# Scratch choice for the first-node test in the edge-list validation and record-building section on the Vector engine

A Trainium2 kernel in raw Bass, reviewed for correctness before it was run.

## The reference

~~~python
import numpy as np
import jax
import jax.numpy as jnp
def _softmax(x, axis=-1):
    return jax.nn.softmax(x, axis=axis)
def _gelu(x):
    return jax.nn.gelu(x, approximate=True)
def _silu(x):
    return jax.nn.silu(x)
def _sigmoid(x):
    return jax.nn.sigmoid(x)
def _layernorm(x, axis=-1, eps=1e-05):
    m = jnp.mean(x, axis=axis, keepdims=True)
    v = jnp.var(x, axis=axis, keepdims=True)
    return (x - m) / jnp.sqrt(v + eps)
def _scatter_add(tgt, idx, src, axis=0):
    return tgt.at[idx].add(src)
def _segment_sum(src, seg, n):
    return jax.ops.segment_sum(src, seg, n)
kernel_name = 'mk_gnn_resnorm_d1_gnn_r64_036fb8'
def setup_inputs(seed: int=0):
    np.random.seed(seed)
    _w = jnp.asarray
    def _rec_inputs():
        import jax
        import jax.numpy as jnp
        _gk = jax.random.key(seed)
        x = -0.0002117 + 1 * jax.random.normal(jax.random.fold_in(_gk, 1), (50000, 512), jnp.float32)
        _s = jax.random.randint(jax.random.fold_in(_gk, 2), (6250,), 0, 50000, jnp.int32)
        _d = jax.random.randint(jax.random.fold_in(_gk, 3), (6250,), 0, 50000, jnp.int32)
        _loop = jnp.arange(50000, dtype=jnp.int32)
        src = jnp.concatenate([_s, _d, _loop])
        dst = jnp.concatenate([_d, _s, _loop])
        _o = jnp.argsort(dst, stable=True)
        src = src[_o]
        dst = dst[_o]
        return (x, src, dst)
    x, src, dst = _rec_inputs()
    def _L0_gnn_setup():
        import jax, jax.numpy as jnp
        import numpy as np
        N_NODES = 50000
        N_EDGES = 1500000
        D = 512
        LN_EPS = 1e-05
        def _layer_norm(x, gamma, beta):
            mu = jnp.mean(x, axis=-1, keepdims=True)
            var = jnp.mean(jnp.square(x - mu), axis=-1, keepdims=True)
            return (x - mu) * jax.lax.rsqrt(var + LN_EPS) * gamma + beta
        key = jax.random.key(seed)
        ks = jax.random.split(key, 8)
        scale = 1.0 / np.sqrt(D)
        return {'node_feature': jax.random.normal(ks[0], (N_NODES, D), dtype=jnp.float32), 'edge_index': jax.random.randint(ks[1], (2, N_EDGES), 0, N_NODES, dtype=jnp.int32), 'W_l': jax.random.uniform(ks[2], (D, D), jnp.float32, -scale, scale), 'b_l': jnp.zeros((D,), jnp.float32), 'W_r': jax.random.uniform(ks[3], (D, D), jnp.float32, -scale, scale), 'gamma': jnp.ones((D,), jnp.float32), 'beta': jnp.zeros((D,), jnp.float32)}
    _L0_gnn_all = _L0_gnn_setup()
    _L0_gnn_in = {k: v for k, v in _L0_gnn_all.items() if k in ('W_l', 'b_l', 'W_r', 'gamma', 'beta')}
    del _L0_gnn_all
    return {'x': x, 'src': src, 'dst': dst, 'L0_gnn_W_l': _L0_gnn_in['W_l'], 'L0_gnn_b_l': _L0_gnn_in['b_l'], 'L0_gnn_W_r': _L0_gnn_in['W_r'], 'L0_gnn_gamma': _L0_gnn_in['gamma'], 'L0_gnn_beta': _L0_gnn_in['beta']}
def reference(x, src, dst, L0_gnn_W_l, L0_gnn_b_l, L0_gnn_W_r, L0_gnn_gamma, L0_gnn_beta):
    import jax
    import jax.numpy as jnp
    def _L0_gnn_ref(node_feature, edge_index, W_l, b_l, W_r, gamma, beta):
        import jax, jax.numpy as jnp
        import numpy as np
        N_NODES = 50000
        N_EDGES = 1500000
        D = 512
        LN_EPS = 1e-05
        def _layer_norm(x, gamma, beta):
            mu = jnp.mean(x, axis=-1, keepdims=True)
            var = jnp.mean(jnp.square(x - mu), axis=-1, keepdims=True)
            return (x - mu) * jax.lax.rsqrt(var + LN_EPS) * gamma + beta
        n = node_feature.shape[0]
        residual = node_feature
        h = _layer_norm(node_feature, gamma, beta)
        src, dst = (edge_index[0], edge_index[1])
        summed = jax.ops.segment_sum(h[src], dst, num_segments=n)
        cnt = jax.ops.segment_sum(jnp.ones((src.shape[0],), h.dtype), dst, num_segments=n)
        mean = summed / jnp.maximum(cnt, 1.0)[:, None]
        out = mean @ W_l.T + b_l + h @ W_r.T
        out = jax.nn.relu(out)
        return out + residual
    edge_index = jnp.stack([src, dst])
    x = _layernorm(x + _L0_gnn_ref(x, edge_index, L0_gnn_W_l, L0_gnn_b_l, L0_gnn_W_r, L0_gnn_gamma, L0_gnn_beta), axis=-1)
    return x
_drawn_inputs = setup_inputs
def setup_inputs(seed=0):
    import zlib
    import numpy as np
    out = dict(_drawn_inputs(seed))
    spreads = {'L0_gnn_b_l': (0.0, 0.1), 'L0_gnn_gamma': (1.0, 0.2), 'L0_gnn_beta': (0.0, 0.28)}
    factors = {}
    for name, (base, spread) in spreads.items():
        noise = np.random.default_rng([zlib.crc32(name.encode()), seed]).standard_normal(out[name].shape)
        drawn = base * np.exp(spread * noise) if base else spread * noise
        out[name] = jnp.asarray(drawn.astype(out[name].dtype))
    for name, factor in factors.items():
        out[name] = (out[name] * factor).astype(out[name].dtype)
    return out
~~~

## The kernel before

This version failed with a data race:

~~~text
RaceCondition: Single-core race (core 0)
WRITE(sums) without proper synchronization with prior op READ(sums) which is DVE instruction #17, but this WRITE is only synchronized with DVE instructions through #16.
Prior Instruction I-2022 : DVE TensorTensor wait:S[dve_setup_chain]>=8 out=[dt.float32@v_sum_set:[[1, 1], [1, 1]]] in=[dt.float32@v_sum_set:[[1, 1], [1, 1]], dt.float32@sums_set+4112:[[6168, 1], [1, 1]]] op=AluOpType.add  update:S[violations]++1
Current Instruction I-2025 : DVE TensorTensor out=[dt.float32@sums_set+4112:[[6168, 125], [1, 500]]] in=[dt.int32@e_prev_set:[[500, 125], [1, 500]], dt.int32@sums_set+2056:[[6168, 125], [1, 500]]] op=AluOpType.is_equal  update:S[dve_setup_chain]++1
~~~

Parts that the change does not touch are left out, as marked.

~~~python
import concourse.bass as bass
from concourse import mybir
from contextlib import ExitStack
LANES = 128
PAIR = 2
UNROLL = 6
WINDOW = 128
STRIDE = 120
RUN = WINDOW - STRIDE + 1
FAR = 1 << 20
class Step:
    def __init__(self, at, total, reg=None):
        self.at, self.total, self.reg = at, total, reg
    def plus(self, k):
        return Step(self.at + k, self.total, self.reg)
    def exists(self):
        return self.reg is not None or 0 <= self.at < self.total
    def times(self, m, k):
        if self.reg is None:
            return m * self.at + k
        return self.reg * (m * UNROLL) + (m * self.at + k)
    def slot(self, n):
# ... lines 23 to 37 left out
def gnn_kernel(nc, x, src, dst, w_l, b_l, w_r, gamma, beta, out):
    f32, f32r, i32 = mybir.dt.float32, mybir.dt.float32r, mybir.dt.int32
    ALU, ACT, AX = mybir.AluOpType, mybir.ActivationFunctionType, mybir.AxisListType
    N, D = x.shape
    E = src.shape[0]
    KC = D // LANES
    EPS = 1e-5
    GROUP = PAIR * LANES
    NG = -(-N // GROUP)
    P = max(p for p in range(1, LANES + 1) if E % p == 0)
    C = E // P
    MORE = max(E - N, 0)
    NA = max(-(-MORE // (PAIR * STRIDE)), 1)
    ROWS = NA * PAIR * STRIDE + WINDOW
    BODIES = NG // UNROLL
    PER_BODY = -(-C // BODIES)
    QUOTA = [PER_BODY * (u + 1) // UNROLL - PER_BODY * u // UNROLL for u in range(UNROLL)]
    CPAD = PER_BODY * -(-NG // UNROLL)
    SUMW = D + 4
    NT = -(-N // LANES)
    SROWS = LANES * -(-(N + LANES) // LANES)
    STATW = D + 2
    assert C <= D
    dense = nc.dram_tensor("dense_edges", (ROWS, 3), i32, kind="Internal").ap()
    sums = nc.dram_tensor("pass_b_sums", (N, STATW), f32, kind="Internal").ap()
    table = nc.dram_tensor("sum_table", (SROWS, SUMW), f32, kind="Internal").ap()
    ctx = ExitStack()
    with ctx:
        def sb(name, shape, dt=f32):
            return ctx.enter_context(nc.sbuf_tensor(name, shape, dt))
        def sem(name):
            return ctx.enter_context(nc.semaphore(name))
# ... lines 70 to 75 left out
        X = sb("x_rows", [LANES, UNROLL, PAIR, D])
        G = sb("src_rows", [LANES, 2, PAIR, D])
        ZX = sb("z_rows", [LANES, 2, PAIR, D])
        ZG = sb("z_src", [LANES, 2, PAIR, D])
        XT = sb("z_T", [LANES, 2, PAIR, D])
        T = sb("sums", [LANES, UNROLL, PAIR, STATW])
        XH, XL = sb("z_T_hi", [LANES, 2, PAIR, D], f32r), sb("z_T_lo", [LANES, 2, PAIR, D], f32r)
        SH, SL = sb("mean_T_hi", [LANES, D], f32r), sb("mean_T_lo", [LANES, D], f32r)
        Y = sb("y_rows", [LANES, 2, PAIR, D])
        O = sb("out_rows", [LANES, 2, PAIR, D])
        SEL = sb("same_dst", [LANES, 2, PAIR, LANES])
        DB = sb("dst_wide", [LANES, 2, PAIR, LANES])
# ... lines 88 to 92 left out
        IDX = sb("edge_idx", [LANES, UNROLL, PAIR, 3], i32)
        NID = sb("node_idx", [LANES, UNROLL, PAIR], i32)
        DCF = sb("dst_f", [LANES, UNROLL, PAIR])
        CNT, RC = sb("count", [LANES, 2, PAIR]), sb("rcount", [LANES, 2, PAIR])
# ... lines 97 to 99 left out
        def copy_of_list(i):
            return T[0:P, 2 + i // PAIR, i % PAIR, 0:C]
        e_d, e_s, e_next = (copy_of_list(i).bitcast(i32) for i in range(3))
        e_prev, e_run, e_no = (sb(name, [P, C], i32) for name in ("e_prev", "e_run", "e_no"))
        f_a, f_b, f_v, f_nl = (copy_of_list(i) for i in range(4, 8))
        v_sum = sb("v_sum", [P, 1])
        flag = sb("flag", [1, 1], i32)
        REC = sb("records", [P, CPAD, 4], i32)
        STG = sb("rec_stage", [P, UNROLL, max(QUOTA), 4], i32)
# ... lines 109 to 113 left out
        PT = [ctx.enter_context(nc.psum_tensor(f"pT{t}", [LANES, D], f32)) for t in range(PAIR)]
        PS = [ctx.enter_context(nc.psum_tensor(f"pS{t}", [LANES, D], f32)) for t in range(PAIR)]
        PL = [ctx.enter_context(nc.psum_tensor(f"pL{t}", [LANES, D], f32)) for t in range(PAIR)]
        PR = [ctx.enter_context(nc.psum_tensor(f"pR{t}", [LANES, D], f32)) for t in range(PAIR)]
        PZ = [PL, PR]
        W_BANKS = (PS + PL, PR + PT[::-1])
# ... lines 120 to 123 left out
        s_bias, s_setup = sem("bias_psum"), sem("setup_done")
        s_chain, s_viol, s_flagp, s_flag = sem("dve_setup_chain"), sem("violations"), sem("flag_psum"), sem("flag_set")
        s_passed = sem("waits_passed")
        s_tail, s_pool0 = sem("tail_written"), sem("pool_setup_chain")
# ... lines 128 to 186 left out
        EDGE_DVE, EDGE_ACT, EDGE_PE = 17, 2, 2
        T_DVE, T_ACT, T_PE = 16, 5, 2
# ... lines 189 to 201 left out
        def _(sp):
            sp.dma_start(e_d[:, :], dst.rearrange("(p c) -> p c", c=C)).then_inc(s_edges, 16)
            sp.dma_start(e_s[:, :], src.rearrange("(p c) -> p c", c=C)).then_inc(s_edges, 16)
            sp.wait_ge(s_pad, 1)
# ... lines 206 to 222 left out
                if s.plus(-UNROLL).exists():
                    sp.wait_ge(b_y, s.plus(-UNROLL).times(PAIR, PAIR))
                sp.dma_start(X[:, s.slot(UNROLL), :, :], node_rows(x, s)).then_inc(b_ld[s.slot(UNROLL)], 16)
            def b_store_sums(s):
                sp.wait_ge(b_t, s.times(PAIR, PAIR))
                if s.at == NG - 1:
                    sp.wait_ge(b_ts[s.plus(-1).slot(2)], s.plus(-1).turn(2, 16, 16))
                sp.dma_start(node_rows(sums, s), T[:, s.slot(2), :, :]).then_inc(b_ts[s.slot(2)], 16)
            def b_store(s):
                sp.wait_ge(b_out, s.times(PAIR, PAIR))
                if s.at == NG - 1:
                    sp.wait_ge(b_st[s.plus(-1).slot(2)], s.plus(-1).turn(2, 16, 16))
                sp.dma_start(node_rows(out, s), O[:, s.slot(2), :, :]).then_inc(b_st[s.slot(2)], 16)
            def a_load(n):
                old = n.plus(-UNROLL)
                if old.exists():
                    for done in (a_gx, a_gg, a_gt):
                        wait_alone(sp, done[n.slot(UNROLL)], n.turn(UNROLL, 16 * PAIR))
                    wait_alone(sp, a_prep, old.times(1, 1))
                for t, rows in enumerate(windows(n)):
                    sp.dma_start(IDX[:, n.slot(UNROLL), t, :], rows).then_inc(a_idx[n.slot(UNROLL)], 16)
            def step_b(s):
                if s.plus(5).exists():
                    b_load(s.plus(5))
                if s.plus(-2).exists():
                    b_store(s.plus(-2))
                if s.exists():
                    b_store_sums(s)
                if s.at == NG - 2 and s.reg is None:
                    sp.wait_ge(s_tail, 16)
                    for u in range(UNROLL):
                        sp.wait_ge(b_sc[u], 16 * QUOTA[u] * len([i for i in range(u, NG, UNROLL) if scatters(i)]))
                    for n in range(min(5, NA)):
                        a_load(Step(n, NA))
            def step_a(s):
                n = s.plus(5)
                if n.exists() and (s.reg is not None or s.at >= 0):
                    a_load(n)
            def fast():
                sp.wait_ge(s_pool0, 2)
                sp.dma_start(dense[MORE:ROWS, :].rearrange("(a r) c -> a (r c)", a=1),
                             tail_rec[0:1, :]).then_inc(s_tail, 16)
                run_steps(sp, NG, 5, 2, step_b)
                run_steps(sp, NA, 5, 2, step_a)
                for i in range(2):
                    sp.wait_ge(a_st[i], 16 * PAIR * len(range(i, NA, 2)))
            def general():
                sp.wait_ge(s_setup, 1)
                sp.wait_ge(s_pool0, 2)
                zero = S2[:, :]
                with sp.Fori(0, SROWS // LANES) as i:
                    sp.dma_start(table[bass.ds(i * LANES, LANES), :], zero).then_inc(g_zero, 16)
                sp.wait_ge(g_zero, 16 * (SROWS // LANES))
                with sp.Fori(0, C) as k:
                    sp.dma_start(IDX[0:P, 0, 0, 0:1],
                                 src[bass.ds(k * P, P)].rearrange("(p c) -> p c", c=1)).then_inc(g_ld, 16)
                    sp.dma_start(IDX[0:P, 0, 0, 1:2],
                                 dst[bass.ds(k * P, P)].rearrange("(p c) -> p c", c=1)).then_inc(g_ld, 16)
                    wait_alone(sp, g_add, k * 16 + 16)
                def tile(i, base):
                    sp.dma_start(X[:, 0, 0, :], x[base, :]).then_inc(g_in, 16)
                    sp.dma_start(S2[:, :], table[base, :]).then_inc(g_in, 16)
                    sp.wait_ge(g_act, TILE_ACT(i, 5))
                    sp.dma_start(out[base, :], O[:, 0, 0, :]).then_inc(g_st, 16)
                    wait_alone(sp, g_st, i * 16 + 16)
                with sp.Fori(0, NT - 1) as i:
                    tile(i, bass.ds(i * LANES, LANES))
                tile(NT - 1, slice(N - LANES, N))
            when_fast(sp, fast, general)
        @block.gpsimd
        def _(pool):
            pool.memset(ident[:, :], 0.0).then_inc(s_id0, 1)
            pool.memset(ones[:, :], 1.0)
            pool.memset(earlier[:, :], 1.0).then_inc(s_id0, 1)
            pool.wait_ge(s_id0, 2)
            pool.affine_select(out=ident[:, :], in_=ident[:, :], compare_op=ALU.not_equal, fill=1.0,
                               base=0, pattern=[[-1, LANES]], channel_multiplier=1)
            pool.affine_select(out=earlier[:, :], in_=earlier[:, :], compare_op=ALU.is_gt, fill=0.0,
                               base=0, pattern=[[-1, LANES]], channel_multiplier=1)
            pool.iota(e_no[:, :], pattern=[[1, C]], base=0, channel_multiplier=C)
            pool.iota(IDX[:, 0, 0, 0:1], pattern=[[0, 1]], base=0, channel_multiplier=1).then_inc(s_const, 1)
            pool.memset(tail_rec[:, :], FAR)
            pool.memset(STG[:, :, :, :], 0).then_inc(s_pool0, 1)
            pool.memset(S2[:, :], 0.0).then_inc(s_pool0, 1)
            pool.wait_ge(s_viol, 2)
            pool.memset(T[:, 2:, :, :], 0.0).then_inc(s_pool0, 1)
            def b_scatter(s):
                q, u = QUOTA[s.slot(UNROLL)], s.slot(UNROLL)
                if not q or s.reg is None and not scatters(s.at):
                    return
                col = s.turn(UNROLL, PER_BODY, sum(QUOTA[:u]))
                if s.plus(-UNROLL).exists():
                    pool.wait_ge(b_sc[u], s.turn(UNROLL, 16 * q))
                cols = slice(col, col + q) if s.reg is None else bass.ds(col, q)
                pool.tensor_copy(STG[:, u, 0:q, :], REC[:, cols, :]).then_inc(b_stage, 1)
                wait_alone(pool, b_stage, s.times(1, 1))
                for j in range(q):
                    pool.indirect_dma_start(
                        out=dense[:, :], out_offset=bass.IndirectOffsetOnAxis(ap=STG[:, u, j, 3:4], axis=0),
                        in_=STG[:, u, j, 0:3], in_offset=None,
                        bounds_check=ROWS - 1, oob_is_err=False).then_inc(b_sc[u], 16)
            def step_b(s):
                if s.exists():
                    b_scatter(s)
                n = s.plus(1)
                if n.exists():
                    for t in range(PAIR):
                        pool.wait_ge(b_hi, n.times(PAIR, t + 1))
                        if s.plus(-1).exists():
                            pool.wait_ge(b_z, s.plus(-1).times(PAIR, t + 1))
                        pool.tensor_tensor(XL[:, n.slot(2), t, :], XT[:, n.slot(2), t, :],
                                           XH[:, n.slot(2), t, :].bitcast(f32), ALU.subtract).then_inc(b_lo, 1)
            def gather(to, rows, idx, done):
                pool.indirect_dma_start(out=to, out_offset=None, in_=rows,
                                        in_offset=bass.IndirectOffsetOnAxis(ap=idx, axis=0),
                                        bounds_check=N - 1, oob_is_err=False).then_inc(done, 16)
            def gather_rows(n):
                q = n.slot(UNROLL)
                pool.wait_ge(a_idx[q], n.turn(UNROLL, 16 * PAIR, 16 * PAIR))
                if n.plus(-UNROLL).exists():
                    wait_alone(pool, a_y, n.plus(-UNROLL).times(PAIR, PAIR))
                for t in range(PAIR):
                    gather(X[:, q, t, :], x[:, :], IDX[:, q, t, 1:2], a_gx[q])
            def gather_sources(n):
                q = n.slot(UNROLL)
                if n.plus(-2).exists():
                    wait_alone(pool, a_zg, n.plus(-2).times(PAIR, PAIR))
                for t in range(PAIR):
                    gather(G[:, n.slot(2), t, :], x[:, :], IDX[:, q, t, 0:1], a_gg[q])
            def gather_sums(n):
                q = n.slot(UNROLL)
                if n.plus(-UNROLL).exists():
                    wait_alone(pool, a_t1, n.plus(-UNROLL).times(PAIR, PAIR))
                for t in range(PAIR):
                    gather(T[:, q, t, :], sums[:, :], IDX[:, q, t, 1:2], a_gt[q])
            EARLY = min(2, NA)
            def step_a(s):
                n, y = s.plus(4), s.plus(-2)
                if n.exists() and (s.reg is not None or n.at >= EARLY):
                    gather_rows(n)
                    gather_sums(n)
                if y.exists():
                    for t in range(PAIR):
                        wait_alone(pool, a_out, y.times(PAIR, t + 1))
                        pool.indirect_dma_start(
                            out=out[:, :], out_offset=bass.IndirectOffsetOnAxis(ap=NID[:, y.slot(UNROLL), t:t + 1], axis=0),
                            in_=O[:, y.slot(2), t, :], in_offset=None,
                            bounds_check=N - 1, oob_is_err=False).then_inc(a_st[y.slot(2)], 16)
                if n.exists() and (s.reg is not None or n.at >= EARLY):
                    gather_sources(n)
            def fast():
                pool.wait_ge(s_viol, 2)
                run_steps(pool, NG, 5, 2, step_b)
                for n in range(EARLY):
                    wait_alone(pool, a_idx[n], 16 * PAIR)
                    gather_sources(Step(n, NA))
                wait_alone(pool, b_y, NG * PAIR)
                for n in range(EARLY):
                    gather_rows(Step(n, NA))
                b_done(pool)
                for n in range(EARLY):
                    gather_sums(Step(n, NA))
                run_steps(pool, NA, 5, 2, step_a)
            def general():
                pool.wait_ge(g_setup, 1)
                with pool.Fori(0, C) as k:
                    wait_alone(pool, g_ld, k * 32 + 32)
                    gather(G[0:P, 0, 0, :], x[:, :], IDX[0:P, 0, 0, 0:1], g_gat)
                    wait_alone(pool, g_dve, CHUNK_DVE(k, EDGE_DVE))
                    pool.indirect_dma_start(
                        out=table[:, :], out_offset=bass.IndirectOffsetOnAxis(ap=NID[0:P, 0, 0:1], axis=0),
                        in_=S2[0:P, :], in_offset=None, bounds_check=SROWS - 1, oob_is_err=True,
                        compute_op=ALU.add).then_inc(g_add, 16)
            when_fast(pool, fast, general)
        @block.vector
        def _(dve):
            v = nc.vector
            links = [0]
            def link(ins):
                links[0] += 1
                ins.then_inc(s_chain, 1)
                dve.wait_ge(s_chain, links[0])
            v.memset(e_next[:, :], N)
            v.memset(e_prev[:, :], -1)
            v.memset(e_run[:, :], N).then_inc(s_pad, 1)
            v.memset(eps1[:, :], EPS)
            v.memset(eps4[:, :], EPS / 4)
            v.memset(REC[:, :, :], FAR)
            dve.wait_ge(s_edges, 16 * 8)
            dve.wait_ge(s_const, 1)
            link(v.tensor_tensor(f_a[:, :], e_next[:, :], e_d[:, :], ALU.subtract))
            v.tensor_scalar(f_nl[:, :], f_a[:, :], 0.0, None, ALU.is_equal)
            link(v.tensor_tensor(f_b[:, :], e_s[:, :], e_d[:, :], ALU.is_equal))
            link(v.scalar_tensor_tensor(out=f_b[:, :], in0=f_a[:, :], scalar=1.0, in1=f_b[:, :],
                                        op0=ALU.is_equal, op1=ALU.mult))
            v.tensor_tensor(f_v[:, :], e_run[:, :], e_d[:, :], ALU.is_equal)
            link(v.tensor_tensor(f_b[:, :], f_b[:, :], f_nl[:, :], ALU.add))
            link(v.tensor_tensor(f_v[:, :], f_v[:, :], f_b[:, :], ALU.subtract))
            link(v.reduce_sum(v_sum[:, :], f_v[:, :], AX.X))
            link(v.tensor_scalar(v_sum[:, :], v_sum[:, :], float(C), None, ALU.add))
            link(v.tensor_scalar(f_a[0:1, 0:1], e_d[0:1, 0:1], 0.0, None, ALU.not_equal))
            v.tensor_tensor(v_sum[0:1, :], v_sum[0:1, :], f_a[0:1, 0:1], ALU.add).then_inc(s_viol, 1)
            v.tensor_copy(REC[:, 0:C, 0], e_s[:, :])
            v.tensor_copy(REC[:, 0:C, 1], e_d[:, :])
            link(v.tensor_tensor(f_a[:, :], e_prev[:, :], e_d[:, :], ALU.is_equal))
            link(v.tensor_scalar(f_a[:, :], f_a[:, :], float(FAR), None, ALU.mult))
            link(v.tensor_tensor(REC[:, 0:C, 2], f_a[:, :], e_d[:, :], ALU.add))
            link(v.tensor_scalar(f_nl[:, :], f_nl[:, :], float(-FAR), float(FAR), ALU.mult, ALU.add))
            link(v.tensor_tensor(f_a[:, :], e_no[:, :], e_d[:, :], ALU.subtract))
            link(v.tensor_tensor(REC[:, 0:C, 3], f_a[:, :], f_nl[:, :], ALU.add))
            v.tensor_copy(lane_no[:, :], IDX[:, 0, 0, 0:1]).then_inc(s_viol, 1)
            dve.wait_ge(s_viol, 2)
            for t in range(PAIR):
                link(v.tensor_scalar(slot_far[:, t:t + 1], lane_no[:, :], float(STRIDE), float(FAR),
                                     ALU.is_ge, ALU.mult))
            dve.wait_ge(s_flagp, 1)
            v.tensor_copy(flag[:, :], PT[0][0:1, 0:1]).then_inc(s_flag, 1)
            dve.wait_ge(s_small, 48)
            v.tensor_scalar(gcol[:, :], gcol[:, :], 0.5, None, ALU.mult)
            for k in range(KC):
                v.tensor_copy(bwide[:, k, :], wide(bcol[:, k:k + 1], LANES)).then_inc(s_half, 1)
            def low_parts(banks, hi, lo, hi_ready, done, n=0):
                for k, bank in enumerate(banks):
                    dve.wait_ge(hi_ready, n + k + 1)
                    v.scalar_tensor_tensor(out=lo[:, k, :], in0=bank[:, :], scalar=gcol[:, k:k + 1],
                                           in1=hi[:, k, :].bitcast(f32), op0=ALU.mult,
                                           op1=ALU.subtract).then_inc(done, 1)
            dve.wait_ge(s_half, KC)
            low_parts(W_BANKS[0], ws_hi, ws_lo, s_whi, s_wlo)
            low_parts(W_BANKS[1], wl_hi, wl_lo, s_whi, s_wlo, KC)
            dve.wait_ge(s_bias, 1)
            v.tensor_scalar(bias_s[:, :], PS[0][:, :], 0.5, None, ALU.mult).then_inc(s_setup, 1)
            def reciprocal(st, s, sd_ready, done):
                wait_alone(dve, sd_ready, s.times(1, 1))
                return v.reciprocal(st[3][:, s.slot(st[6]), :], st[2][:, s.slot(2), :]).then_inc(done, 1)
            def minus_mean(st, s, rs_done, done):
                dve.wait_ge(rs_done, s.times(1, 1))
                v.scalar_tensor_tensor(out=st[4][:, s.slot(st[6]), :], in0=st[1][:, s.slot(2), :, 0], scalar=-1.0,
                                       in1=st[3][:, s.slot(st[6]), :], op0=ALU.mult, op1=ALU.mult).then_inc(done, 1)
            def y_stats(s, t, y_done, bn_done):
                dve.wait_ge(y_done, s.times(PAIR, t + 1))
                v.bn_stats(ys[0][:, s.slot(2), t, :], Y[:, s.slot(2), t, :]).then_inc(bn_done, 1)
            def y_aggr(s, t, bn_done, var_done):
                wait_alone(dve, bn_done, s.times(PAIR, t + 1))
                v.bn_aggr(ys[1][:, s.slot(2), t, :], ys[0][:, s.slot(2), t, :]).then_inc(var_done, 1)
            def step_b(s):
                n, e = s.plus(3), s.plus(-1)
                slot = s.slot(2)
                def total(t):
                    dve.wait_ge(b_z, s.times(PAIR, t + 1))
                    if s.plus(-2).exists() and t == 0:
                        dve.wait_ge(b_ts[slot], s.turn(2, 16))
                    v.tensor_tensor(T[:, slot, t, 0:D], PZ[slot][t][:, :], bias_s[:, :], ALU.add).then_inc(b_t, 1)
                def rectified(t):
                    if s.plus(-2).exists():
                        dve.wait_ge(b_out, s.plus(-2).times(PAIR, t + 1))
                    dve.wait_ge(b_t, s.times(PAIR, t + 1))
                    v.scalar_tensor_tensor(out=Y[:, slot, t, :], in0=T[:, slot, t, 0:D], scalar=0.0,
                                           in1=X[:, s.slot(UNROLL), t, :], op0=ALU.max, op1=ALU.add).then_inc(b_y, 1)
                def x_stats(t):
                    if t == 0:
                        dve.wait_ge(b_ld[n.slot(UNROLL)], n.turn(UNROLL, 16, 16))
                        if s.plus(1).exists():
                            dve.wait_ge(b_zn, s.plus(1).times(PAIR, PAIR))
                    v.bn_stats(xs[0][:, n.slot(2), t, :], X[:, n.slot(UNROLL), t, :]).then_inc(b_bn, 1)
                if s.exists():
                    total(0)
                if e.exists():
                    reciprocal(ys, e, b_ysd, b_yrs)
                if s.exists():
                    v.tensor_scalar(T[:, slot, :, D:STATW], xs[5][:, s.slot(UNROLL), :, :], -1.0, None,
                                    ALU.mult)
                    rectified(0)
                if e.exists():
                    minus_mean(ys, e, b_yrs, b_ynm)
                if s.exists():
                    total(1)
                if n.exists():
                    x_stats(0)
                if s.exists():
                    rectified(1)
                if n.exists():
                    x_stats(1)
                if s.exists():
                    y_stats(s, 0, b_y, b_ybn)
                if n.exists():
                    for t in range(PAIR):
                        wait_alone(dve, b_bn, n.times(PAIR, t + 1))
                        v.bn_aggr(xs[1][:, n.slot(2), t, :], xs[0][:, n.slot(2), t, :]).then_inc(b_var, 1)
                if s.exists():
                    y_stats(s, 1, b_y, b_ybn)
                if n.exists():
                    reciprocal(xs, n, b_sd, b_rs)
                if s.exists():
                    y_aggr(s, 0, b_ybn, b_yvar)
                if n.exists():
                    minus_mean(xs, n, b_rs, b_nm)
                if s.exists():
                    y_aggr(s, 1, b_ybn, b_yvar)
            def step_a(s):
                e, m, n, g = s.plus(-1), s.plus(1), s.plus(2), s.plus(3)
                slot, q = s.slot(2), s.slot(UNROLL)
                def total(t):
                    if t == 0:
                        dve.wait_ge(a_gt[q], s.turn(UNROLL, 16 * PAIR, 16 * PAIR))
                        dve.wait_ge(a_rc, s.times(1, 1))
                    dve.wait_ge(a_z, s.times(PAIR, t + 1))
                    if s.plus(-2).exists():
                        dve.wait_ge(a_out, s.plus(-2).times(PAIR, t + 1))
                    v.scalar_tensor_tensor(out=Y[:, slot, t, :], in0=PZ[slot][t][:, :], scalar=RC[:, slot, t:t + 1],
                                           in1=T[:, q, t, 0:D], op0=ALU.mult, op1=ALU.add).then_inc(a_t1, 1)
                def rectified(t):
                    dve.wait_ge(a_t1, s.times(PAIR, t + 1))
                    v.scalar_tensor_tensor(out=Y[:, slot, t, :], in0=Y[:, slot, t, :], scalar=0.0,
                                           in1=X[:, q, t, :], op0=ALU.max, op1=ALU.add).then_inc(a_y, 1)
                def same_dst(t):
                    if s.exists():
                        dve.wait_ge(a_U, s.times(PAIR, PAIR))
                    dve.wait_ge(a_D, n.times(PAIR, t + 1))
                    v.tensor_scalar(SEL[:, n.slot(2), t, :], PT[t][:, 0:LANES], DCF[:, n.slot(UNROLL), t:t + 1],
                                    None, ALU.is_equal).then_inc(a_sel, 1)
                def dst_wide():
                    r = g.slot(UNROLL)
                    if m.exists():
                        dve.wait_ge(a_D, m.times(PAIR, PAIR))
                    dve.wait_ge(a_idx[r], g.turn(UNROLL, 16 * PAIR, 16 * PAIR))
                    for t in range(PAIR):
                        v.tensor_copy(DB[:, g.slot(2), t, :], wide(IDX[:, r, t, 1:2], LANES))
                    v.tensor_copy(DCF[:, r, :], IDX[:, r, :, 1])
                    old = g.plus(-UNROLL)
                    if old.exists():
                        dve.wait_ge(a_st[old.slot(2)], old.turn(2, 16 * PAIR, 16 * PAIR))
                    v.tensor_tensor(NID[:, r, :], IDX[:, r, :, 2], slot_far[:, :], ALU.add).then_inc(a_prep, 1)
                def low_part(t):
                    dve.wait_ge(a_hi, m.times(PAIR, t + 1))
                    if e.exists():
                        dve.wait_ge(a_z, e.times(PAIR, t + 1))
                    v.tensor_tensor(XL[:, m.slot(2), t, :], PS[t][:, :], XH[:, m.slot(2), t, :].bitcast(f32),
                                    ALU.subtract).then_inc(a_lo, 1)
                def source_stats(t):
                    if t == 0:
                        dve.wait_ge(a_gg[g.slot(UNROLL)], g.turn(UNROLL, 16 * PAIR, 16 * PAIR))
                        if m.exists():
                            dve.wait_ge(a_zg, m.times(PAIR, PAIR))
                    v.bn_stats(gs[0][:, g.slot(2), t, :], G[:, g.slot(2), t, :]).then_inc(a_bn, 1)
                def source_aggr(t):
                    wait_alone(dve, a_bn, g.times(PAIR, t + 1))
                    v.bn_aggr(gs[1][:, g.slot(2), t, :], gs[0][:, g.slot(2), t, :]).then_inc(a_var, 1)
                if s.exists():
                    total(0)
                if e.exists():
                    reciprocal(ys, e, a_ysd, a_yrs)
                if n.exists():
                    reciprocal(gs, n, a_sd, a_rs)
                if m.exists():
                    dve.wait_ge(a_cnt, m.times(1, 1))
                    v.tensor_scalar(CNT[:, m.slot(2), :], CNT[:, m.slot(2), :], 1.0, None, ALU.add).then_inc(a_cnt1, 1)
                if e.exists():
                    minus_mean(ys, e, a_yrs, a_ynm)
                if n.exists():
                    minus_mean(gs, n, a_rs, a_nm)
                    for t in range(PAIR):
                        same_dst(t)
                if g.exists():
                    dst_wide()
                if s.exists():
                    rectified(0)
                if m.exists():
                    low_part(0)
                if s.exists():
                    total(1)
                if m.exists():
                    low_part(1)
                if s.exists():
                    rectified(1)
                if m.exists():
                    dve.wait_ge(a_cnt1, m.times(1, 1))
                    v.reciprocal(RC[:, m.slot(2), :], CNT[:, m.slot(2), :]).then_inc(a_rc, 1)
                if g.exists():
                    source_stats(0)
                if n.exists():
                    dve.wait_ge(a_sel, n.times(PAIR, PAIR))
                    v.reduce_sum(CNT[:, n.slot(2), :], SEL[:, n.slot(2), :, :], AX.X).then_inc(a_cnt, 1)
                if s.exists():
                    y_stats(s, 0, a_y, a_ybn)
                if g.exists():
                    source_stats(1)
                    source_aggr(0)
                if s.exists():
                    y_stats(s, 1, a_y, a_ybn)
                if g.exists():
                    source_aggr(1)
                if s.exists():
                    y_aggr(s, 0, a_ybn, a_yvar)
                if s.exists():
                    y_aggr(s, 1, a_ybn, a_yvar)
            def fast():
                run_steps(dve, NG, 5, 2, step_b)
                dve.wait_ge(b_out, NG * PAIR)
                run_steps(dve, NA, 5, 2, step_a)
            def general():
                def count(at):
# ... lines 625 to 634 left out
                with dve.Fori(0, C) as k:
# ... lines 636 to 652 left out
                    then(v.tensor_scalar(CNT[0:P, 0, 0:1], CNT[0:P, 0, 0:1], 0.0, None, ALU.is_gt))
                    then(v.tensor_scalar(RC[0:P, 0, 0:1], lane_no[0:P, :], float(N), None, ALU.add))
                    then(v.tensor_tensor(RC[0:P, 0, 0:1], RC[0:P, 0, 0:1], DCF[0:P, 0, 0:1], ALU.subtract))
                    then(v.tensor_tensor(RC[0:P, 0, 0:1], RC[0:P, 0, 0:1], CNT[0:P, 0, 0:1], ALU.mult))
                    then(v.tensor_tensor(NID[0:P, 0, 0:1], RC[0:P, 0, 0:1], DCF[0:P, 0, 0:1], ALU.add))
                    dve.wait_ge(g_pe, CHUNK_PE(k, 2))
                    then(v.tensor_copy(S2[0:P, 0:D], PL[0][0:P, :]))
                    then(v.memset(SEL[0:P, 0, 1, 0:P], 0.0))
                    assert seen[0] == EDGE_DVE
                def tile(i):
# ... lines 663 to 678 left out
                    dve.wait_ge(g_pe, TILE_PE(i, 2))
                    then(v.tensor_tensor(Y[:, 0, 0, :], PL[0][:, :], bias_r[:, :], ALU.add))
                    then(v.scalar_tensor_tensor(out=Y[:, 0, 0, :], in0=bias_l[:, :], scalar=CNT[:, 0, 1:2],
                                                in1=Y[:, 0, 0, :], op0=ALU.mult, op1=ALU.add))
                    then(v.scalar_tensor_tensor(out=Y[:, 0, 0, :], in0=Y[:, 0, 0, :], scalar=0.0,
                                                in1=X[:, 0, 0, :], op0=ALU.max, op1=ALU.add))
                    then(v.bn_stats(ys[0][:, 0, 0, :], Y[:, 0, 0, :]))
                    then(v.bn_aggr(ys[1][:, 0, 0, :], ys[0][:, 0, 0, :]))
# ... lines 687 to 806 left out
        def _(pe):
# ... lines 808 to 819 left out
            pe.wait_ge(s_const, 1)
            pe.wait_ge(s_viol, 1)
            m_.matmul(PT[0][0:1, 0:1], v_sum[:, :], ones[0:P, 0:1], start=True, stop=True).then_inc(s_flagp, 1)
            def bias_row(bank, raw, stop=False):
                for k in range(KC):
# ... lines 825 to 932 left out
_INS = ["x", "src", "dst", "L0_gnn_W_l", "L0_gnn_b_l", "L0_gnn_W_r", "L0_gnn_gamma", "L0_gnn_beta"]
def kernel(**inputs):
# ... lines 935 to 940 left out
    for name in _INS:
        a = _np.ascontiguousarray(inputs[name])
        arrays[f"in_{name}"] = a
        args.append(nc.dram_tensor(f"in_{name}", a.shape, _mybir.dt.from_np(a.dtype), kind="ExternalInput").ap())
    shape = arrays["in_x"].shape
    result = nc.dram_tensor("result", shape, _mybir.dt.float32, kind="ExternalOutput").ap()
# ... lines 947 to 950 left out
~~~

## The change

The setup section checks that the sorted edge list has the shape the fast path needs, then builds the compact edge records. The last term of the check, whether the first destination is node 0, needs one scratch element. The change puts that element in `f_b`, which is finished by then, instead of `f_a`, which the record building soon rewrites. The aim is to remove the reported write-after-read conflict without adding a wait to the chain.

~~~diff
--- before.py
+++ after.py
@@ -419,10 +419,10 @@
             link(v.tensor_tensor(f_b[:, :], f_b[:, :], f_nl[:, :], ALU.add))
             link(v.tensor_tensor(f_v[:, :], f_v[:, :], f_b[:, :], ALU.subtract))
             link(v.reduce_sum(v_sum[:, :], f_v[:, :], AX.X))
             link(v.tensor_scalar(v_sum[:, :], v_sum[:, :], float(C), None, ALU.add))
-            link(v.tensor_scalar(f_a[0:1, 0:1], e_d[0:1, 0:1], 0.0, None, ALU.not_equal))
-            v.tensor_tensor(v_sum[0:1, :], v_sum[0:1, :], f_a[0:1, 0:1], ALU.add).then_inc(s_viol, 1)
+            link(v.tensor_scalar(f_b[0:1, 0:1], e_d[0:1, 0:1], 0.0, None, ALU.not_equal))
+            v.tensor_tensor(v_sum[0:1, :], v_sum[0:1, :], f_b[0:1, 0:1], ALU.add).then_inc(s_viol, 1)
             v.tensor_copy(REC[:, 0:C, 0], e_s[:, :])
             v.tensor_copy(REC[:, 0:C, 1], e_d[:, :])
             link(v.tensor_tensor(f_a[:, :], e_prev[:, :], e_d[:, :], ALU.is_equal))
             link(v.tensor_scalar(f_a[:, :], f_a[:, :], float(FAR), None, ALU.mult))
~~~

## The check

The check is the build for the chip, then a run in the instruction-level simulator with its race detector on. The run must end, and the outputs must be finite and agree with the reference within bounds. The ways it can end:

A. it passes
B. a data race: two accesses to the same memory (SBUF, PSUM or DRAM) that nothing orders, a PSUM bank conflict among them
C. a semaphore race: a wait that different increments can meet, or an increment or clear that is not ordered with a wait and can change what the wait sees
D. deadlock or hang: instructions wait on each other for ever, whether the build finds the cycle, the simulator stops, or the run times out
E. NaN or inf turns up in an output or on the way
F. wrong values: finite, but they differ from the reference by more than the check allows
G. a read of memory that was never written or still holds another tile's data, or an access out of bounds
H. the build refuses the kernel: no space, an operand or instruction that the hardware rules do not allow, or a check of the builder such as low-precision accumulation
I. the chip stops the program with an error

## The review, before the run

**The reported conflict.** By count, the Vector instructions are six memsets (#1–#6), `f_a` (#7), and so on to the `not_equal` (#16). The `v_sum[0:1, :]` add is #17, the two REC copies are #18 and #19, and the `is_equal` into `f_a` is #20. The eighth `link` waits on #16, so nothing before #20 waited for #17. With the change #17 reads `f_b[0:1, 0:1]`, and no later Vector instruction writes `f_b`. The last earlier accesses to `f_a` are #8 and #10, both covered by the third link. #20 is therefore ordered.

**New write into `f_b`.** Its last previous readers are the add into itself (#12, link 4) and `f_v - f_b` (#13, link 5). Link 5 is waited on before the `reduce_sum`, so #16 may overwrite element [0,0]. #17 reads it behind `s_chain >= 8`. The full `f_b` list has already been folded into `f_v`, so the overwrite loses nothing. The Trainium skill's VectorE page says program order alone does not make a same-engine read-after-write safe; here each dependent pair has a link.

**Later writer of the same bytes.** `f_b` is `T[0:P, 4, 1, 0:C]`. The pool runs `pool.memset(T[:, 2:, :, :], 0.0)` behind `pool.wait_ge(s_viol, 2)`. The increments are #17, then the `lane_no` copy, both on the in-order Vector queue. Value 2 covers #17's read and every list read before it. The list DMAs are covered because Vector waited for `s_edges` at 16 * 8.

**Rest of the chain.**
- `f_a` is rewritten by `is_equal`, the `FAR` multiply and `e_no - e_d`; each write follows a linked read.
- The `f_nl` rewrite follows #12, which is covered.
- REC columns 0 and 1 are unlinked but touch disjoint elements. The REC memset is behind several links.
- `lane_no` is read for `slot_far` after `dve.wait_ge(s_viol, 2)`.

**Flag.** PE waits for `s_viol >= 1`, which only #17 can supply first. `v_sum` is not written afterwards. Values are unchanged: per partition, sum(`f_v - f_b`) + C, plus the first-node term in partition 0. For sorted edges with self-loops last this is 0, so the fast path is taken.

**Sizes.** E = 62500 gives P = 125 and C = 500, which fits D = 512. Lists 0–2 and 4–7 occupy T slots 2–5. Pass B uses only slots 0 and 1 through `slot(2)`, so it cannot meet the lists or the memset. `e_no` reaches 62499 and `FAR` plus a node id stays below 2^24, so the fp32 arithmetic is exact.

**T slots 2–5 in pass A.** `gather_sums` for n = 2..5 has no `a_t1` wait. The pool waits on its own `b_stage` many times in pass B, after the memset, which orders the memset before those gathers.

**STG on the pool.** The memset and the later `tensor_copy` share an engine, and the pool never waits on `s_pool0` itself. SP waits for `s_pool0 >= 2` before its X loads. The pool's first `b_hi` wait depends on those loads, so the order holds transitively before the first scatter.

**Deadlock.** The number of links and increments is unchanged. Pool raises `s_const` before blocking on `s_viol`, and SP needs only `s_pad` for the shifted lists. No cycle appears.

**Build.** Only an operand changed. The dtype, the [1,1] shape and the start partition 0 are the same, so the build risk is negligible.

**Least trusted place.** The previous run stopped at instruction #20, so everything after it is untested in this form. The sharing of T between the lists, the pool memset and the pass A gathers deserves the least trust, along with the omitted ScalarE and PE sections. PE's later reuse of `PT[0]` as a weight bank, after the flag copy, is in unseen lines. Every visible ordering closes.

Chances: A 76%, B 11%, C 2%, D 3%, E 1%, F 3%, G 3%, H 0.5%, I 0.5%.

Forecast: A

## The result

The version passed the check.

## Why

The earlier run places the fault. Count the Vector instructions in code order. The six memsets are #1 to #6, the first `f_a` write is #7, the `not_equal` is #16 and the add into `v_sum[0:1, :]` is #17. The two REC copies are #18 and #19, and `link(v.tensor_tensor(f_a[:, :], e_prev[:, :], e_d[:, :], ALU.is_equal))` is #20. The report names #17 as the reader and says that the write is "only synchronized with DVE instructions through #16". Its `sums_set+4112` is list 4, which is `f_a`: slot 4, and 4 * 2 * 514 = 4112.

**Why #20 was open.** `link` puts its wait after its own instruction, so the eighth wait lands on #17. #17 itself signals `s_viol`, and Vector does not wait on that until after the records are built. Nothing before #20 waited for #17.

**Why #20 is closed now.** #17 reads `f_b[0:1, 0:1]`, which is list 5 and starts at 4626. The remaining earlier reads of `f_a` are #8 and #10. The waits of links 2 and 3 cover them long before #20.

**Why the new bytes are free.** #16 overwrites one element of `f_b`. The last readers of the old contents are #12 (`f_b + f_nl`) and #13 (`f_v - f_b`). Links 4 and 5 cover them. By #14 the list is folded into `f_v`, so no value is lost. #17's read of the new element stands behind link 8.

**The next writer of `f_b`.** This is `pool.memset(T[:, 2:, :, :], 0.0)`, behind `pool.wait_ge(s_viol, 2)`. Only #17 and the `lane_no` copy raise `s_viol` in the code shown, so a value of 2 needs both. The read is over before the memset. Pass B uses T slots 0 and 1 through `s.slot(2)`, so its Vector writes miss slot 4.

**Slips that could have broken it.**
- `f_nl` as scratch would have cleared the race too, since link 9 covers #17 before the later `f_nl` rewrite. That rewrite, however, feeds `REC[:, 0:C, 3]`. With a first destination of 0 the element becomes 0, so the first record gets `FAR` added to its index. It would then be dropped, which is wrong whenever node 0 has an edge before its last one. Not run.
- The same `f_b` write placed between #12 and #13 would, for a list that passes the test, have put a 0 over a 1 and altered the sum that `f_v` carries. Not run.
- `pool.wait_ge(s_viol, 1)` would still have covered #17, but not the record building that reads the lists after it. Not run.

**What the evidence does not settle.** The pass clears every access on the path that ran, but the report before it stopped at the first race, so no run isolates each later ordering. Which branch `when_fast` took is not shown. By reading it should be the fast one for sorted edges with the self-loops last and no run of one destination long enough for the `e_run` test to find, but the branch code and the loading of `e_run` are left out. The cost against an added wait on #17 is not measured.

## On a chip

The pass speaks for the simulator and its race detector; no chip run is shown. The Trainium skill's VectorE page measures stale same-engine reads when no semaphore stands between two Vector instructions, and in the code both the `f_b` and the `v_sum` read of #17 stand behind a wait. Timing and the behaviour of either branch on a chip remain open.

## The review in hindsight

The review was right, and the deciding step was the count. It placed the reader at #17 and the writer at #20, then noted that "nothing before #20 waited for #17", which is what the tool report says. It then did the second half of the work: it looked for the last earlier readers of `f_b` (#12 and #13, links 4 and 5) and the next writer (the pool memset behind `s_viol` 2). A change of scratch buffer can fail on either side, so both were needed.

It also checked that the overwritten element was no longer needed as a value, which a race detector would not report. Its remaining doubt, that everything after #20 was untested, was fair, because the earlier run stopped there. One statement was loose: the sum is 0 only if the `e_run` test also finds nothing, which the review did not say. It could have added that `f_nl`, by reading, would have cleared this race and could still have spoiled a record, which shows why the check of values matters.

## What to carry to other kernels

When a race is removed by moving a temporary to another buffer, check the new buffer on three sides: earlier readers and writers, later readers and writers on every engine and DMA queue, and whether anyone still needs the overwritten value. Count which instruction each wait lands on, because a helper that waits after its own instruction leaves an unlinked instruction following it uncovered until a later wait covers it. Work out which buffer a report names from its offset before choosing the replacement.
